# Re-spreading the per-quad routing chain over the attention head slots, moving the rank matmuls to the fourth batch of a quad, and giving them fp16 operands

A Trainium2 kernel in raw Bass, reviewed for correctness before it was run.

## The reference

~~~python
import numpy as np
import jax
import jax.numpy as jnp
def _softmax(x, axis=-1):
    return jax.nn.softmax(x, axis=axis)
def _gelu(x):
    return jax.nn.gelu(x, approximate=True)
def _silu(x):
    return jax.nn.silu(x)
def _sigmoid(x):
    return jax.nn.sigmoid(x)
def _layernorm(x, axis=-1, eps=1e-05):
    m = jnp.mean(x, axis=axis, keepdims=True)
    v = jnp.var(x, axis=axis, keepdims=True)
    return (x - m) / jnp.sqrt(v + eps)
def _scatter_add(tgt, idx, src, axis=0):
    return tgt.at[idx].add(src)
def _segment_sum(src, seg, n):
    return jax.ops.segment_sum(src, seg, n)
kernel_name = 'mk_flamingo_gated_d1_seqx_r4_fe80a8'
def setup_inputs(seed: int=0):
    np.random.seed(seed)
    _w = jnp.asarray
    def _rec_inputs():
        import jax
        import jax.numpy as jnp
        _rk = jax.random.key(seed)
        x = 0.002226 + 0.9996 * jax.random.normal(jax.random.fold_in(_rk, 1), (32, 112, 256), jnp.float32)
        _lenS = 112 - jax.random.randint(jax.random.fold_in(_rk, 7), (32,), 0, max(1, 112 // 4) + 1, jnp.int32)
        _lenS2 = 375 - jax.random.randint(jax.random.fold_in(_rk, 8), (32,), 0, max(1, 375 // 4) + 1, jnp.int32)
        _ctx_1024P = jax.random.normal(jax.random.fold_in(_rk, 11), (32, 16, 256), jnp.float32)
        _ctx_1024c = jax.random.dirichlet(jax.random.fold_in(_rk, 511), 0.3 * jnp.ones((16,), jnp.float32), (32, 375))
        _ctx_1024t = jnp.einsum('bsk,bkd->bsd', _ctx_1024c, _ctx_1024P)
        _ctx_1024t = _ctx_1024t * jax.lax.rsqrt(jnp.mean(jnp.square(_ctx_1024t)) + 1e-12) * 0.953939
        ctx_1024 = -7.10856e-05 + 0.999911 * (_ctx_1024t + 0.3 * jax.random.normal(jax.random.fold_in(_rk, 611), (32, 375, 256), jnp.float32))
        _validS = jnp.arange(112)[None, :] < _lenS[:, None]
        _validS2 = jnp.arange(375)[None, :] < _lenS2[:, None]
        _causal = jnp.tril(jnp.ones((112, 112), dtype=bool))
        mask_BxS2_bk0 = jnp.logical_not(jnp.broadcast_to(_validS2[:, :], (32, 375)))
        _g = jax.random.normal(jax.random.fold_in(_rk, 9001), (2, 1), jnp.float32)
        _g = jnp.sign(_g) * jnp.maximum(jnp.abs(_g), 1.0) + (_g == 0) * 1.0
        g_xattn = _g[0]
        g_ffn = _g[1]
        return (x, ctx_1024, mask_BxS2_bk0, g_xattn, g_ffn)
    x, ctx_1024, mask_BxS2_bk0, g_xattn, g_ffn = _rec_inputs()
    def _L0_xattn_setup():
        import jax, jax.numpy as jnp
        import numpy as np
        HEADS = 8
        DIM_HEAD = 64
        SCALE = DIM_HEAD ** (-0.5)
        LN_EPS = 1e-05
        NEG_INF = -1e+30
        def layernorm(x, gamma, beta):
            mu = jnp.mean(x, axis=-1, keepdims=True)
            var = jnp.var(x, axis=-1, keepdims=True)
            return (x - mu) * jax.lax.rsqrt(var + LN_EPS) * gamma + beta
        key = jax.random.key(seed)
        ks = jax.random.split(key, 8)
        b, f, n, d, inner = (8, 2048, 64, 256, HEADS * DIM_HEAD)
        x = jax.random.normal(ks[0], (b, f, d), dtype=jnp.float32)
        latents = jax.random.normal(ks[1], (b, n, d), dtype=jnp.float32)
        key_padding_mask = jax.random.randint(ks[2], (b, f), 0, 2) > 0
        s = 0.02
        return {'x': x, 'latents': latents, 'key_padding_mask': key_padding_mask, 'kv_gate': jnp.float32(-4.0), 'gamma_media': jnp.ones((d,), jnp.float32), 'beta_media': jnp.zeros((d,), jnp.float32), 'gamma_lat': jnp.ones((d,), jnp.float32), 'beta_lat': jnp.zeros((d,), jnp.float32), 'Wq': jax.random.normal(ks[3], (d, inner), jnp.float32) * s, 'Wk': jax.random.normal(ks[4], (d, inner), jnp.float32) * s, 'Wv': jax.random.normal(ks[5], (d, inner), jnp.float32) * s, 'Wout': jax.random.normal(ks[6], (inner, d), jnp.float32) * s}
    _L0_xattn_all = _L0_xattn_setup()
    _L0_xattn_in = {k: v for k, v in _L0_xattn_all.items() if k in ('kv_gate', 'gamma_media', 'beta_media', 'gamma_lat', 'beta_lat', 'Wq', 'Wk', 'Wv', 'Wout')}
    del _L0_xattn_all
    def _L0_ffn_setup():
        import jax, jax.numpy as jnp
        import numpy as np
        E, K = (8, 2)
        key = jax.random.key(seed)
        ks = jax.random.split(key, 5)
        B, S, H, I = (2, 256, 256, 1024)
        scale_h = 1.0 / np.sqrt(H)
        scale_i = 1.0 / np.sqrt(I)
        return {'hidden_states': jax.random.normal(ks[0], (B, S, H), jnp.float32), 'conf_w': jax.random.normal(ks[1], (E, H), jnp.float32) * 0.1 * scale_h, 'conf_b': jnp.zeros((E,), jnp.float32), 'gate_w': jax.random.normal(ks[2], (E, I, H), jnp.float32) * scale_h, 'up_w': jax.random.normal(ks[3], (E, I, H), jnp.float32) * scale_h, 'down_w': jax.random.normal(ks[4], (E, H, I), jnp.float32) * scale_i, 'wealth': jnp.ones((E,), jnp.float32)}
    _L0_ffn_all = _L0_ffn_setup()
    _L0_ffn_in = {k: v for k, v in _L0_ffn_all.items() if k in ('conf_w', 'conf_b', 'gate_w', 'up_w', 'down_w', 'wealth')}
    del _L0_ffn_all
    return {'x': x, 'ctx_1024': ctx_1024, 'mask_BxS2_bk0': mask_BxS2_bk0, 'g_xattn': g_xattn, 'g_ffn': g_ffn, 'L0_xattn_kv_gate': _L0_xattn_in['kv_gate'], 'L0_xattn_gamma_media': _L0_xattn_in['gamma_media'], 'L0_xattn_beta_media': _L0_xattn_in['beta_media'], 'L0_xattn_gamma_lat': _L0_xattn_in['gamma_lat'], 'L0_xattn_beta_lat': _L0_xattn_in['beta_lat'], 'L0_xattn_Wq': _L0_xattn_in['Wq'], 'L0_xattn_Wk': _L0_xattn_in['Wk'], 'L0_xattn_Wv': _L0_xattn_in['Wv'], 'L0_xattn_Wout': _L0_xattn_in['Wout'], 'L0_ffn_conf_w': _L0_ffn_in['conf_w'], 'L0_ffn_conf_b': _L0_ffn_in['conf_b'], 'L0_ffn_gate_w': _L0_ffn_in['gate_w'], 'L0_ffn_up_w': _L0_ffn_in['up_w'], 'L0_ffn_down_w': _L0_ffn_in['down_w'], 'L0_ffn_wealth': _L0_ffn_in['wealth']}
def reference(x, ctx_1024, mask_BxS2_bk0, g_xattn, g_ffn, L0_xattn_kv_gate, L0_xattn_gamma_media, L0_xattn_beta_media, L0_xattn_gamma_lat, L0_xattn_beta_lat, L0_xattn_Wq, L0_xattn_Wk, L0_xattn_Wv, L0_xattn_Wout, L0_ffn_conf_w, L0_ffn_conf_b, L0_ffn_gate_w, L0_ffn_up_w, L0_ffn_down_w, L0_ffn_wealth):
    import jax
    import jax.numpy as jnp
    def _L0_xattn_ref(x, latents, key_padding_mask, kv_gate, gamma_media, beta_media, gamma_lat, beta_lat, Wq, Wk, Wv, Wout):
        import jax, jax.numpy as jnp
        import numpy as np
        HEADS = 8
        DIM_HEAD = 64
        SCALE = DIM_HEAD ** (-0.5)
        LN_EPS = 1e-05
        NEG_INF = -1e+30
        def layernorm(x, gamma, beta):
            mu = jnp.mean(x, axis=-1, keepdims=True)
            var = jnp.var(x, axis=-1, keepdims=True)
            return (x - mu) * jax.lax.rsqrt(var + LN_EPS) * gamma + beta
        b, f, d = x.shape
        n = latents.shape[1]
        x = layernorm(x, gamma_media, beta_media)
        latents = layernorm(latents, gamma_lat, beta_lat)
        kv = jnp.concatenate((x, latents * kv_gate), axis=1)
        q = (latents @ Wq).reshape(b, n, HEADS, DIM_HEAD)
        k = (kv @ Wk).reshape(b, f + n, HEADS, DIM_HEAD)
        v = (kv @ Wv).reshape(b, f + n, HEADS, DIM_HEAD)
        sim = jnp.einsum('bqhd,bkhd->bhqk', q * SCALE, k)
        sim = sim - jax.lax.stop_gradient(jnp.max(sim, axis=-1, keepdims=True))
        valid_feat = ~key_padding_mask
        valid_full = jnp.concatenate((valid_feat, jnp.ones((b, n), dtype=bool)), axis=1)
        sim = jnp.where(valid_full[:, None, None, :], sim, NEG_INF)
        attn = jax.nn.softmax(sim, axis=-1)
        out = jnp.einsum('bhqk,bkhd->bqhd', attn, v).reshape(b, n, HEADS * DIM_HEAD)
        return out @ Wout
    def _L0_ffn_ref(hidden_states, conf_w, conf_b, gate_w, up_w, down_w, wealth):
        import jax, jax.numpy as jnp
        import numpy as np
        E, K = (8, 2)
        x = hidden_states
        confidences = jax.nn.sigmoid(jnp.einsum('bsh,eh->bse', x, conf_w) + conf_b)
        bids = confidences * wealth
        top_bids, selected_experts = jax.lax.top_k(bids, K)
        sorted_bids = -jnp.sort(-bids, axis=-1)
        payments = jnp.broadcast_to(sorted_bids[..., K:K + 1], top_bids.shape)
        routing_weights = jax.nn.softmax(top_bids, axis=-1)
        combine = jnp.sum(jax.nn.one_hot(selected_experts, E, dtype=x.dtype) * routing_weights[..., None], axis=2)
        def ffn(gw, uw, dw):
            g = jnp.einsum('bsh,ih->bsi', x, gw)
            u = jnp.einsum('bsh,ih->bsi', x, uw)
            return jnp.einsum('bsi,hi->bsh', jax.nn.silu(g) * u, dw)
        expert_out = jax.vmap(ffn)(gate_w, up_w, down_w)
        output = jnp.einsum('ebsh,bse->bsh', expert_out, combine)
        return output
    x = x + jnp.tanh(g_xattn[0]) * _L0_xattn_ref(ctx_1024, _layernorm(x, axis=-1), mask_BxS2_bk0, L0_xattn_kv_gate, L0_xattn_gamma_media, L0_xattn_beta_media, L0_xattn_gamma_lat, L0_xattn_beta_lat, L0_xattn_Wq, L0_xattn_Wk, L0_xattn_Wv, L0_xattn_Wout)
    x = x + jnp.tanh(g_ffn[0]) * _L0_ffn_ref(_layernorm(x, axis=-1), L0_ffn_conf_w, L0_ffn_conf_b, L0_ffn_gate_w, L0_ffn_up_w, L0_ffn_down_w, L0_ffn_wealth)
    return x
_drawn_inputs = setup_inputs
def setup_inputs(seed=0):
    import zlib
    import numpy as np
    out = dict(_drawn_inputs(seed))
    spreads = {'L0_xattn_gamma_media': (1.0, 0.6),
     'L0_xattn_beta_media': (0.0, 0.8),
     'L0_xattn_gamma_lat': (1.0, 0.6),
     'L0_xattn_beta_lat': (0.0, 0.535),
     'L0_ffn_conf_b': (0.0, 0.1),
     'L0_ffn_wealth': (1.0, 0.2)}
    factors = {'L0_xattn_Wq': 4.792, 'L0_xattn_Wk': 5.414}
    for name, (base, spread) in spreads.items():
        noise = np.random.default_rng([zlib.crc32(name.encode()), seed]).standard_normal(out[name].shape)
        drawn = base * np.exp(spread * noise) if base else spread * noise
        out[name] = jnp.asarray(drawn.astype(out[name].dtype))
    for name, factor in factors.items():
        out[name] = (out[name] * factor).astype(out[name].dtype)
    return out
~~~

## The kernel before

This version passed the check below.

Parts that the change does not touch are left out, as marked.

~~~python
from contextlib import ExitStack
import concourse.bass as bass
from concourse import mybir
F32 = mybir.dt.float32
F32R = mybir.dt.float32r
F16 = mybir.dt.float16
I32 = mybir.dt.int32
U8 = mybir.dt.uint8
ALU = mybir.AluOpType
ACT = mybir.ActivationFunctionType
AX = mybir.AxisListType
P = 128
B, S, D = 32, 112, 256
SC = 375
CJ, CP = 3, 125
KD = D // P
H, DH = 8, 64
INNER = H * DH
MB = INNER // P
NK = SC + S + 1
QC = NK
TC = NK + S
KC = 4
KR = NK // KC
E, I = 8, 1024
IB = I // P
SCALE = DH ** -0.5
EPS = 1e-5
NEG = -1e30
PQ, PZ, PK, PV_, NPIECE = 0, 2, 4, 4 + MB, 4 + MB + KC
PRO = 2 + NPIECE
QB = MB // 2
SLOT_PIECES = {0: [PQ, PQ + 1], 2: [PK, PK + 1], 3: [PK + 2], 4: [PK + 3, PV_], 5: [PV_ + 1], 6: [PV_ + 2], 7: [PV_ + 3]}
SLOTS = 3
LN_MAX = D ** 0.5
TOP = 2.0 ** 14
P_TOP = 2.0 ** 12
TOK = B * S
PAIRS = B // 2
PADT = -(-(2 * S + P - 1) // P)
CAP = TOK + PADT * P - 2 * S
NT = (2 * TOK + E * (P - 1)) // P
XROWS = E * CAP + P
XW = D + 2
WCOL = 3 * KD * I
WG, WU, WD = 0, KD * I, 2 * KD * I
WPB = B // E
WCH = WCOL // WPB
AHEAD = 4
assert AHEAD * P * E <= 2 * (TOK - 4 * S)
WLD, WAHEAD = 8, 2
ORDER = (0, 2, 3, 1, 4, 5, 6, 7)
QUADS = B // 4
RCHAIN = 20
QUAD_AT = {(1, 2): (0, 1), (1, 3): (2, 3), (1, 4): (4,), (1, 5): (5,), (1, 6): (6,), (1, 7): (7,),
           (2, 0): (8,), (2, 1): (9,), (2, 2): (10,), (2, 3): (11,), (2, 4): (12, 13),
           (3, 0): (16,), (3, 1): (17,), (3, 2): (18,), (3, 3): (19,), (3, 4): (20,)}
PAIR_AT = {(B - 1, 4): (0, 1, 2, 3), (B - 1, 5): (4, 5, 6), (B - 1, 6): (7, 8, 9), (B - 1, 7): (10, 11, 12, 13),
           (B, 3): (16, 17), (B, 4): (18, 19, 20),
           (B + 1, 2): (0, 1, 2, 3, 4), (B + 1, 3): (5, 6, 7, 8, 9), (B + 1, 4): (10, 11, 12, 13),
           (B + 1, 6): (16, 17), (B + 1, 7): (18, 19, 20)}
def build(nc, x, ctxt, mask, scal, lnw, wqkv, wout, confw, confbw, wffn, out):
    xs = nc.dram_tensor("routed_rows", (XROWS, XW), F32).ap()
    wsp = nc.dram_tensor("split_experts", (E, P, 2, WCOL), F32).ap()
    ctx = ExitStack()
    with ctx:
        def sem(name):
            return ctx.enter_context(nc.semaphore(name))
        def sb(name, shape, dt, stack=ctx):
            return stack.enter_context(nc.sbuf_tensor(name, shape, dt))
        def psum(name, shape, stack):
            return stack.enter_context(nc.psum_tensor(name, shape, F32))
        ident = sb("ident", [P, P], F32)
# ... lines 74 to 107 left out
        x1 = [sb(f"x1_{i}", [S, D], F32) for i in range(2)]
        filled = sb("filled", [S, E], F32)
        first_pref = sb("first_pref", [S, E], F32)
        tok_id = sb("tok_id", [S, 4], F32)
        zrow = sb("zrow", [S, 4, 2, XW], F32)
        lg = sb("lg", [S, 4, E], F32)
        ex = sb("ex", [S, 4, E], F32)
        bids = sb("bids", [S, 4, E], F32)
        tmp = sb("tmp", [S, 4, E], F32)
        top = sb("top", [S, 2, 4], F32)
        pick = sb("pick", [S, 4], F32)
        oh = sb("oh", [S, 2, 4, E], F32)
        both = sb("both", [S, 4, E], F32)
        gap = sb("gap", [S, 4], F32)
        gexp = sb("gexp", [S, 4], F32)
        w1 = sb("w1", [S, 4], F32)
        slot = sb("slot", [S, 4, E], F32)
        at_slot = sb("at_slot", [S, 2, 4, E], F32)
        slot_c = sb("slot_c", [S, 2, 4], F32)
        slot_i = sb("slot_i", [S, 2, 4], I32)
        pa = ExitStack()
        kT, v, qT = [None, None], [None, None], [None, None]
        kT[0] = sb("kT0", [P, 2, MB, NK], F16, pa)
        v[0] = sb("v0", [KR, 2, KC, INNER], F16, pa)
        qT[0] = sb("qT0", [P, 2, MB, P], F16, pa)
        zTs = [sb(f"zTs{i}", [P, 2, KD, TC], F16, pa) for i in range(2)]
        zT = sb("zT", [P, KD, TC], F32, pa)
        wr = sb("wr", [P, 4, KD * INNER], F32, pa)
        wparts = sb("wparts", [P, 2, WCH], F32R, pa)
        kT[1] = sb("kT1", [P, 2, MB, NK], F16, pa)
        v[1] = sb("v1", [KR, 2, KC, INNER], F16, pa)
        qT[1] = sb("qT1", [P, 2, MB, P], F16, pa)
        ws = sb("ws", [P, 2, 4, KD * INNER], F16, pa)
        lnv = sb("lnv", [P, 4, KD], F32, pa)
        lnkv = sb("lnkv", [P, 2, KD], F32, pa)
        confT = sb("confT", [P, KD, E], F32, pa)
        confb = sb("confb", [S, 2, E], F32, pa)
        ones = sb("ones", [P, P], F32, pa)
        lnsq = sb("lnsq", [P, 6, KD], F32, pa)
        sq = sb("sq", [P, 8], F32, pa)
        bound = sb("bound", [P, 5], F32, pa)
        small = sb("small", [P, 5], F32, pa)
        fit = sb("fit", [P, 5], F32, pa)
        held = sb("held", [P, 3], F32, pa)
        twice = sb("twice", [P, 2], F32, pa)
        undo = sb("undo", [P, 2], F32, pa)
        sim_undo = sb("sim_undo", [P, 1], F32, pa)
        earlier = sb("earlier", [S, S], F32, pa)
        iot = sb("iot", [P, 64], I32, pa)
        iot2 = sb("iot2", [1, 2, E, E], I32, pa)
        xc = [sb(f"xc{i}", [CP, CJ, D], F32, pa) for i in range(2)]
        xl = [sb(f"xl{i}", [S, D], F32, pa) for i in range(2)]
        xres = [sb(f"xres{i}", [S, D], F32, pa) for i in range(2)]
        mraw = [sb(f"mraw{i}", [S, SC], U8, pa) for i in range(2)]
        madd = [sb(f"madd{i}", [S, NK], F32, pa) for i in range(2)]
        bn = sb("bn", [P, 4, 6], F32, pa)
        mv = sb("mv", [P, 4, 2], F32, pa)
        rs = sb("rs", [P, 4], F32, pa)
        rs_t = sb("rs_t", [P, 4], F32, pa)
        shift = sb("shift", [P, 4], F32, pa)
        z = sb("z", [P, 4, D], F32, pa)
# ... lines 169 to 171 left out
        rsum = [sb(f"rsum{i}", [S, H], F32, pa) for i in range(2)]
        pT = [sb(f"pT{i}", [KR, 2, KC, P], F16, pa) for i in range(2)]
        rinv = sb("rinv", [S, H], F32, pa)
        ao = sb("ao", [S, INNER], F32, pa)
        aoT = sb("aoT", [P, 2, MB, S], F16, pa)
        bn1 = sb("bn1", [S, 6], F32, pa)
        mv1 = sb("mv1", [S, 2], F32, pa)
# ... lines 179 to 192 left out
        lg_P = tP[0:S, 480:480 + E]
        rank_P = ptP[1][0:S, :, S:S + E]
        tot_P = ptP[1][0:S, 0, S + E:S + 2 * E]
        pp.close()
        pa.close()
# ... lines 198 to 224 left out
        s_sim, s_max, s_exp, s_pt = sem("s_sim"), sem("s_max"), sem("s_exp"), sem("s_pt")
        s_pthi, s_ptlo, s_pv = sem("s_pthi"), sem("s_ptlo"), sem("s_pv")
        s_rinv, s_ao, s_aot, s_aohi, s_aolo, s_y, s_x1 = [sem(n) for n in (
            "s_rinv", "s_ao", "s_aot", "s_aohi", "s_aolo", "s_y", "s_x1")]
        s_bn1, s_mv1, s_rch1, s_rs1, s_z2, s_z2t, s_z2c, s_logit, s_lg = [sem(n) for n in (
            "s_bn1", "s_mv1", "s_rch1", "s_rs1", "s_z2", "s_z2t", "s_z2c", "s_logit", "s_lg")]
        s_rexp, s_route, s_oh, s_gexp, s_rank, s_slots, s_zcopy = [sem(n) for n in (
            "s_rexp", "s_route", "s_oh", "s_gexp", "s_rank", "s_slots", "s_zcopy")]
        s_scat = [sem(f"s_scat{i}") for i in range(2)]
        s_wst, s_whi, s_wlo, s_wput = sem("s_wst"), sem("s_whi"), sem("s_wlo"), sem("s_wput")
# ... lines 235 to 244 left out
        def apart(eng):
            eng.sem_inc(s_carry, 1)
        def holds(b, lo, hi):
            return lo <= b <= hi if isinstance(b, int) else True
        def seq(b, n):
# ... lines 250 to 256 left out
        def _(sp):
# ... lines 258 to 335 left out
            for n in range(SLOTS, E):
                last = sp.value_load(tile_end_i[0:1, n - SLOTS:n - SLOTS + 1], min_val=0, max_val=NT)
                sp.wait_ge(s_down, last + 1)
                apart(sp)
                load_expert(n)
# ... lines 341 to 343 left out
        def _(pool):
            nc.gpsimd.memset(ident[:, :], 0.0).then_inc(s_ident, 1)
            nc.gpsimd.memset(ones[:, :], 1.0).then_inc(s_ident, 1)
            nc.gpsimd.memset(minus_half[:, :], -0.5)
            for i in range(2):
# ... lines 349 to 404 left out
            def split_weights(b):
                pool.wait_ge(s_wst, 16 * (b + 1) if isinstance(b, int) else b * 16 + 16)
                need(pool, s_wput, b * 16)
                apart(pool)
# ... lines 409 to 506 left out
        def _(act):
# ... lines 508 to 521 left out
            for i in range(4):
                act.wait_ge(s_wld[i], 16)
                last = nc.scalar.activation(wsq[:, i, :], wr[:, i, :], ACT.Square, accum_out=sq[:, i:i + 1])
            last.then_inc(s_squares, 1)
            def weights_hi(i):
                act.wait_ge(s_fit, 1)
                nc.scalar.activation(ws[:, 0, i, :], wr[:, i, :], ACT.Copy, scale=fit[:, i:i + 1]).then_inc(s_wsplit, 1)
            def norm_rows(b, p, part):
                if part == 0:
                    act.wait_ge(s_rstd, b + 1)
                    need(act, s_piece, 0 if isinstance(b, int) and b == 0 else zseq(b - 1, KD - 1) + 1)
                    for i in range(2):
                        nc.scalar.activation(z[0:CP, i, :], xc[p][:, i, :], ACT.Identity, bias=shift[0:CP, i:i + 1], scale=rs[0:CP, i:i + 1])
                else:
                    nc.scalar.activation(z[0:CP, 2, :], xc[p][:, 2, :], ACT.Identity, bias=shift[0:CP, 2:3], scale=rs[0:CP, 2:3])
                    nc.scalar.activation(z[0:S, 3, :], xl[p][:, :], ACT.Identity, bias=shift[0:S, 3:4], scale=rs[0:S, 3:4]).then_inc(s_z, 1)
# ... lines 538 to 548 left out
            def piece_hi(b, p, n):
                act.wait_ge(s_piece, seq(b - 1, n) + 1)
                src = fP[n % 2]
                if n < PZ:
                    o, i = qT[p][:, 0, n * QB:(n + 1) * QB, 0:S], src[:, 0:QB * S].rearrange("p (m s) -> p m s", m=QB)
                elif n < PV_:
                    o, i = kT[p][:, 0, n - PK, :], src[:, 0:NK]
                else:
                    o, i = v[p][:, 0, n - PV_, :], src[0:KR, 0:INNER]
                nc.scalar.activation(o, i, ACT.Copy, scale=1.0 / TOP).then_inc(s_phi, 1)
# ... lines 559 to 564 left out
            def probs_hi(b, h):
                n = b * H + h
                act.wait_ge(s_pt, n + 1)
                need(act, s_pv, n - 1)
                nc.scalar.activation(pT[h % 2][:, 0, :, 0:S], ptP[h % 2][0:KR, :, 0:S], ACT.Copy, scale=P_TOP).then_inc(s_pthi, 1)
            def heads_out_hi(b):
                act.wait_ge(s_aot, b + 1)
# ... lines 572 to 586 left out
            def body(b, g, q):
                p = g % 2
                routing = holds(b, 5, B - 1)
                for h in range(H):
                    if h == 4 and holds(b, 1, B):
# ... lines 592 to 597 left out
                    if holds(b, 0, B - 2):
                        for n in SLOT_PIECES.get(h, []):
                            piece_hi(b + 1, 1 - p, n)
                    if h < 2 and holds(b, 1, B):
                        probs_hi(b - 1, H - 2 + h)
                    if h >= 2 and holds(b, 0, B - 1):
                        probs_hi(b, h - 2)
                    if holds(b, 0, B - 1):
                        exps(b, p, h)
                    if h == 7 and holds(b, 1, B):
                        norm2_out(b - 1)
                    if h in (5, 6) and holds(b, 0, B - 4):
                        norm_rows(b + 3, 1 - p, h - 5)
                    if h == 5 and holds(b, 4, B - 1):
                        copy_rows(b - 4, g, q - 1)
                    if h == 1 and g == 1 and routing:
                        route_exps(slice(0, 4), q * 4)
                    if h == 7 and g == 2 and routing:
                        route_gap(slice(0, 4), q - 1)
                    if isinstance(b, int) and b >= B - 1:
                        if (b, h) == (B - 1, 3):
                            route_exps(slice(0, 2), B - 2)
                        if (b, h) == (B, 1):
                            route_gap(slice(0, 2), QUADS - 1)
                            copy_rows(B - 4, 0, QUADS - 1)
                            copy_rows(B - 3, 1, QUADS - 1)
                        if (b, h) == (B, 5):
                            copy_rows(B - 2, 2, QUADS - 1)
                        if (b, h) == (B + 1, 1):
                            route_exps(slice(2, 4), B)
                            copy_rows(B - 1, 3, QUADS - 1)
                        if (b, h) == (B + 1, 5):
                            route_gap(slice(2, 4), QUADS)
            for part in range(2):
                norm_rows(0, 0, part)
# ... lines 633 to 640 left out
            for n in range(NPIECE):
                if n == PZ:
                    rows_out(1)
                    rows_hi(1, 1)
                elif n != PZ + 1:
                    piece_hi(0, 0, n)
            for part in range(2):
# ... lines 648 to 688 left out
        def _(dve):
# ... lines 690 to 721 left out
            def piece_lo(b, p, n):
                dve.wait_ge(s_phi, seq(b - 1, n) + 1)
                src = fP[n % 2]
                if n < PZ:
                    half = slice(n * QB, (n + 1) * QB)
                    o, hi, i = qT[p][:, 1, half, 0:S], qT[p][:, 0, half, 0:S], src[:, 0:QB * S].rearrange("p (m s) -> p m s", m=QB)
                elif n < PV_:
                    o, hi, i = kT[p][:, 1, n - PK, :], kT[p][:, 0, n - PK, :], src[:, 0:NK]
                else:
                    o, hi, i = v[p][:, 1, n - PV_, :], v[p][:, 0, n - PV_, :], src[0:KR, 0:INNER]
                nc.vector.scalar_tensor_tensor(out=o, in0=i, scalar=1.0 / TOP, in1=hi, op0=ALU.mult, op1=ALU.subtract).then_inc(s_plo, 1)
            def masked_max(b, p, h):
                n = b * H + h
# ... lines 735 to 741 left out
            def probs_lo(b, h):
                n = b * H + h
                dve.wait_ge(s_pthi, n + 1)
                nc.vector.scalar_tensor_tensor(out=pT[h % 2][:, 1, :, 0:S], in0=ptP[h % 2][0:KR, :, 0:S], scalar=P_TOP,
                                               in1=pT[h % 2][:, 0, :, 0:S], op0=ALU.mult, op1=ALU.subtract).then_inc(s_ptlo, 1)
# ... lines 747 to 777 left out
                return ap.unsqueeze(1).to_broadcast([S, rows.stop - rows.start, E])
            def per_batch(ap, rows):
                return ap.unsqueeze(2).to_broadcast([S, rows.stop - rows.start, E])
            chain = [0]
            def after_last(n):
                need(dve, s_route, n * RCHAIN + chain[0])
            def link(ins):
                chain[0] += 1
                ins.then_inc(s_route, 1)
            def route(n, rows, step):
                if step < 14:
                    choose(n, rows, step)
                elif step < 18:
                    weigh_choice(n, rows, step)
                else:
                    place(n, rows, step)
            def choose(n, rows, step):
                if step == 0:
                    chain[0] = 0
                    dve.wait_ge(s_rexp, n + 1)
                    link(nc.vector.tensor_scalar(tmp[:, rows, :], ex[:, rows, :], 1.0, None, ALU.add))
                    return
                after_last(n)
                c, m = (0, step - 3) if step < 8 else (1, step - 9)
                if step == 1:
                    link(nc.vector.reciprocal(bids[:, rows, :], tmp[:, rows, :]))
                elif step == 2:
                    link(nc.vector.tensor_tensor(bids[:, rows, :], bids[:, rows, :], per_expert(confb[:, 1, :], rows), ALU.mult))
                elif step == 8:
                    link(nc.vector.scalar_tensor_tensor(out=bids[:, rows, :], in0=oh[:, 0, rows, :], scalar=-3.0e38, in1=bids[:, rows, :],
                                                        op0=ALU.mult, op1=ALU.add))
                elif m == 0:
                    link(nc.vector.tensor_reduce(top[:, c, rows], bids[:, rows, :], AX.X, ALU.max))
                elif m == 1:
                    link(nc.vector.tensor_tensor(tmp[:, rows, :], bids[:, rows, :], per_batch(top[:, c, rows], rows), ALU.is_equal))
                elif m == 2:
                    link(nc.vector.tensor_tensor(tmp[:, rows, :], tmp[:, rows, :], per_expert(first_pref[:, :], rows), ALU.mult))
                elif m == 3:
                    link(nc.vector.tensor_reduce(pick[:, rows], tmp[:, rows, :], AX.X, ALU.max))
                else:
                    link(nc.vector.tensor_tensor(oh[:, c, rows, :], per_expert(first_pref[:, :], rows), per_batch(pick[:, rows], rows), ALU.is_equal))
                if step == 13:
                    after_last(n)
                    nc.vector.tensor_tensor(gap[:, rows], top[:, 1, rows], top[:, 0, rows], ALU.subtract)
                    nc.vector.tensor_tensor(both[:, rows, :], oh[:, 0, rows, :], oh[:, 1, rows, :], ALU.add).then_inc(s_oh, 1)
            def route_rank(n, rows):
                dve.wait_ge(s_rank, n + 1)
                link(nc.vector.tensor_tensor(slot[:, rows, :], rank_P[:, rows, :], per_expert(filled[:, :], rows), ALU.add))
                after_last(n)
                link(nc.vector.tensor_tensor(filled[:, :], filled[:, :], tot_P, ALU.add))
            def weigh_choice(n, rows, step):
                if step == 16:
                    dve.wait_ge(s_gexp, n + 1)
                    link(nc.vector.tensor_scalar(w1[:, rows], gexp[:, rows], 1.0, None, ALU.add))
                else:
                    after_last(n)
                    link(nc.vector.reciprocal(w1[:, rows], w1[:, rows]))
            def place(n, rows, step):
                after_last(n)
                width = rows.stop - rows.start
                if step == 18:
                    for half in range(2):
                        if rows.start <= half * 2 < rows.stop:
                            need(dve, s_scat[half], (QUADS - 1 if rows.stop - rows.start == 2 else n) * 64)
                    nc.vector.tensor_scalar(zrow[:, rows, 0, D + 1:D + 2], w1[:, rows].unsqueeze(2), gates[0:S, 1:2], None, ALU.mult)
                    nc.vector.scalar_tensor_tensor(out=zrow[:, rows, 1, D + 1:D + 2], in0=w1[:, rows].unsqueeze(2), scalar=gates[0:S, 1:2],
                                                   in1=gexp[:, rows].unsqueeze(2), op0=ALU.mult, op1=ALU.mult)
                    nc.vector.tensor_copy(zrow[:, rows, :, D:D + 1].bitcast(I32).rearrange("p g c w -> p g (c w)"),
                                          tok_id[:, rows].unsqueeze(2).to_broadcast([S, width, 2]))
                    link(nc.vector.tensor_tensor(at_slot[:, :, rows, :], oh[:, :, rows, :],
                                                 slot[:, rows, :].unsqueeze(1).to_broadcast([S, 2, width, E]), ALU.mult))
                elif step == 19:
                    if width == 4:
                        nc.vector.tensor_scalar(tok_id[:, :], tok_id[:, :], float(4 * S), None, ALU.add)
                    link(nc.vector.tensor_reduce(slot_c[:, :, rows], at_slot[:, :, rows, :], AX.X, ALU.add))
                    assert chain[0] == RCHAIN, chain[0]
                else:
                    nc.vector.tensor_copy(slot_i[:, :, rows], slot_c[:, :, rows]).then_inc(s_slots, 1)
            def over(ap):
                return ap.unsqueeze(1).to_broadcast([1, E, E])
            def count_rows():
                tlink(nc.vector.tensor_tensor(counts[:, :], filled[0:1, :], reg_off[:, :], ALU.subtract))
            def order_experts():
                need(dve, s_route, (QUADS - 1) * RCHAIN)
                count_rows()
                tlink(nc.vector.scalar_tensor_tensor(out=key[:, :], in0=counts[0:1, :], scalar=float(E), in1=first_pref[0:1, :],
# ... lines 864 to 869 left out
                tlink(nc.vector.tensor_copy(order_i[:, :], order_f[:, :]))
                tlink(nc.vector.tensor_tensor(placed[:, :, :], at_place[:, :, :], over(reg_off[:, :]), ALU.mult))
                tlink(nc.vector.tensor_reduce(region[:, 0:E], placed[:, :, :], AX.X, ALU.add))
                tlink(nc.vector.tensor_scalar(first_f[:, :], turn[:, 0:AHEAD], float(P), region[:, 0:1], ALU.mult, ALU.add))
                nc.vector.tensor_copy(first_i[:, :], first_f[:, :]).then_inc(s_order, 1)
            def pad_rows():
                nc.vector.tensor_copy(pad_row_i[:, :], filled[0:1, :]).then_inc(s_padr, 1)
            tchain = [0]
            def tlink(ins):
                tchain[0] += 1
                ins.then_inc(s_tabch, 1)
                dve.wait_ge(s_tabch, tchain[0])
            def body(b, g, q):
                p = g % 2
                routing = holds(b, 5, B - 1)
                for h in range(H):
                    if h == 3 and holds(b, 1, B):
                        heads_out(b - 1, 1 - p)
                    if holds(b, 0, B - 1):
                        masked_max(b, p, h)
                    if h == 2 and holds(b, 1, B):
                        sums_inverse(b - 1, 1 - p)
                    if routing and (g, h) in QUAD_AT:
                        for step in QUAD_AT[(g, h)]:
                            route(q - 1, slice(0, 4), step)
                    if h == 1 and holds(b, 2, B + 1):
                        logits(b - 2, (g - 2) % 4)
                    if h == 1 and holds(b, 0, B - 3):
                        latents_out(b + 2)
                    if holds(b, 0, B - 2):
                        for n in SLOT_PIECES.get(h, []):
                            piece_lo(b + 1, 1 - p, n)
                    if h == 4 and holds(b, 1, B):
                        heads_out_lo(b - 1)
                    if h == 6 and holds(b, 1, B):
                        norm2(b - 1, (g - 1) % 4)
                    if h == 5 and g == 2 and routing:
                        dve.wait_ge(s_pthi, b * H + (h - 1))
                        route_rank(q - 1, slice(0, 4))
                    if isinstance(b, int) and (b, h) == (B, 3):
                        route_rank(QUADS - 1, slice(0, 2))
                        need(dve, s_route, (QUADS - 1) * RCHAIN + chain[0])
                        pad_rows()
                    if isinstance(b, int) and (b, h) == (B + 1, 5):
                        route_rank(QUADS, slice(2, 4))
                    if isinstance(b, int) and (b, h) in PAIR_AT:
                        for step in PAIR_AT[(b, h)]:
                            route(QUADS - 1 + (b == B + 1), slice(2, 4) if b == B + 1 else slice(0, 2), step)
                    if h < 2 and holds(b, 1, B):
                        probs_lo(b - 1, H - 2 + h)
                    if h >= 2 and holds(b, 0, B - 1):
# ... lines 921 to 956 left out
            slink(7, nc.vector.reciprocal(undo[:, :], twice[:, :]))
            nc.vector.tensor_scalar(sim_undo[:, :], undo[:, 0:1], -SCALE, None, ALU.mult)
            dve.wait_ge(s_gate, 1)
            nc.vector.tensor_scalar(gates[:, 0:1], gates[:, 0:1], undo[:, 1:2], None, ALU.mult).then_inc(s_fit, 1)
            weights_lo(0)
            dve.wait_ge(s_fit, 3)
            latents_out(0)
            weights_lo(1).then_inc(s_wready, 1)
            weights_lo(2)
            weights_lo(3).then_inc(s_wready, 1)
            norm_stats(2, 0)
            dve.wait_ge(s_const, 1)
            for n in range(NPIECE):
                if n == PZ:
                    latents_out(1)
                elif n != PZ + 1:
                    piece_lo(0, 0, n)
            for b in range(B + 2):
                body(b, b % 4, b // 4)
            def tile_lo(t, q):
                dve.wait_ge(s_xthi, t + 1)
                nc.vector.tensor_tensor(xT[q][:, 1, :, :], xP[:, :, :], xT[q][:, 0, :, :].bitcast(F32), ALU.subtract).then_inc(s_xtlo, 1)
            def gated(t, i):
                dve.wait_ge(s_silu, t * 2 + (i + 1))
                need(dve, s_at, (t - 1) * 2 + (i + 1))
# ... lines 982 to 1026 left out
            for t in range(59, NT + 1):
                step(t, t % 4)
        @block.tensor
        def _(pe):
            PARTS = [(0, 0), (0, 1), (1, 0)]
            def product(o, lhs, rhs, blocks):
                todo = [(k, a, c) for k in range(blocks) for a, c in PARTS]
                for n, (k, a, c) in enumerate(todo):
                    last = nc.tensor.matmul(o, lhs(k, a), rhs(k, c), start=n == 0, stop=n == len(todo) - 1)
                return last
            def weight(i):
                return ws[:, :, i, :].rearrange("p h (k c) -> p h k c", k=KD)
# ... lines 1039 to 1041 left out
            def rows_T(b):
                pe.wait_ge(s_z, b + 1)
                for k in range(KD):
                    bank_free(zseq(b, k))
                    for i in range(CJ):
                        nc.tensor.transpose(fP[k][:, i * CP:(i + 1) * CP], z[0:CP, i, k * P:(k + 1) * P], ident[0:CP, 0:CP])
                    nc.tensor.transpose(fP[k][:, SC:SC + S], z[0:S, 3, k * P:(k + 1) * P], ident[0:S, 0:S]).then_inc(s_piece, 1)
            def piece(b, p, n):
                if n == PQ:
# ... lines 1051 to 1053 left out
                if n < PZ:
                    for m in range(QB):
                        c = (n * QB + m) * P
                        last = product(o[:, m * S:(m + 1) * S], lambda k, a: weight(0)[:, a, k, c:c + P],
                                       lambda k, a: zTs[p][:, a, k, QC:QC + S], KD)
                elif n < PV_:
                    m = n - PK
                    last = product(o[:, 0:NK], lambda k, a: weight(1)[:, a, k, m * P:(m + 1) * P],
                                   lambda k, a: zTs[p][:, a, k, 0:NK], KD)
                else:
                    c = n - PV_
                    last = product(o[:, 0:INNER], lambda k, a: zTs[p][:, a, k, c * KR:c * KR + P],
                                   lambda k, a: weight(2)[:, a, k, :], KD)
                last.then_inc(s_piece, 1)
            def sims(b, p, h):
                n = b * H + h
                pe.wait_ge(s_plo, seq(b - 1, PK + h // 2) + 1)
                need(pe, s_max, n)
                for t, (a, c) in enumerate(PARTS):
                    for i in range(2):
                        r = slice(i * DH, (i + 1) * DH)
                        last = nc.tensor.matmul(simP[i][:, 0:NK], qT[p][r, a, h // 2, :], kT[p][r, c, h // 2, :],
                                                start=t == 0, stop=t == len(PARTS) - 1)
                        if t == len(PARTS) - 1:
                            last.then_inc(s_sim, 1)
            def probs_T(b, h):
                n = b * H + h
                pe.wait_ge(s_exp, n + 1)
                need(pe, s_ptlo, n - 1)
                for c in range(KC):
                    last = nc.tensor.transpose(ptP[h % 2][0:KR, c, 0:S], pr[h % 2][:, c * KR:(c + 1) * KR], ident[0:S, 0:S])
                last.then_inc(s_pt, 1)
            def values(b, p, h):
                n = b * H + h
# ... lines 1088 to 1093 left out
            def heads_T(b):
                pe.wait_ge(s_ao, b + 1)
                need(pe, s_z2c, b)
                for m in range(MB):
                    last = nc.tensor.transpose(aoT_P[:, m, :], ao[:, m * P:(m + 1) * P], ident[0:S, 0:S])
                last.then_inc(s_aot, 1)
            def out_proj(b):
                pe.wait_ge(s_aolo, b + 1)
                wo = ws[:, :, 3, :].rearrange("p h (m d) -> p h m d", m=MB)
                product(y_P, lambda k, a: aoT[:, a, k, :], lambda k, a: wo[:, a, k, :], MB).then_inc(s_y, 1)
            def norm2_T(b, g):
                pe.wait_ge(s_z2, b + 1)
                for k in range(KD):
                    last = nc.tensor.transpose(z2T_P[:, k, :], z2[g][:, k * P:(k + 1) * P], ident[0:S, 0:S])
                last.then_inc(s_z2t, 1)
            def confidences(b):
                pe.wait_ge(s_z2c, b + 1)
                need(pe, s_lg, b)
                for k in range(KD):
                    last = nc.tensor.matmul(lg_P, z2T[:, k, :], confT[:, k, :], start=k == 0, stop=k == KD - 1)
                last.then_inc(s_logit, 1)
            def ranks(n, lo, hi, busy):
                pe.wait_ge(s_oh, n + 1)
                pe.wait_ge(s_ptlo, busy)
                nc.tensor.matmul(rank_P[:, lo:hi, :], earlier[:, :], both[:, lo:hi, :], start=True, stop=False)
                for g in range(1, hi - lo):
                    nc.tensor.matmul(rank_P[:, lo + g:hi, :], ones[0:S, 0:S], both[:, lo:hi - g, :], start=False, stop=g == hi - lo - 1)
                for g in range(lo, hi):
                    last = nc.tensor.matmul(tot_P, ones[0:S, 0:S], both[:, g, :], start=g == lo, stop=g == hi - 1)
                last.then_inc(s_rank, 1)
            def body(b, g, q):
                p = g % 2
                for h in range(H):
                    if h % 2 == 0 and holds(b, 0, B - 1):
                        sims(b, p, h)
                    if h == 4 and holds(b, 1, B):
                        heads_T(b - 1)
                    if h == 1 and holds(b, 0, B - 3):
                        rows_T(b + 2)
                    if holds(b, 0, B - 2):
                        for n in SLOT_PIECES.get(h, []):
                            piece(b + 1, 1 - p, n)
                    if h == 5 and holds(b, 1, B):
                        out_proj(b - 1)
                    if h == 7 and holds(b, 1, B):
                        norm2_T(b - 1, (g - 1) % 4)
                    if h < 2 and holds(b, 1, B):
                        probs_T(b - 1, H - 2 + h)
                    if h == 5 and g == 2 and holds(b, 5, B - 1):
                        ranks(q - 1, 0, 4, b * H + 2)
                    if isinstance(b, int) and (b, h) == (B, 3):
                        ranks(QUADS - 1, 0, 2, B * H)
                    if isinstance(b, int) and (b, h) == (B + 1, 5):
                        ranks(QUADS, 2, 4, B * H)
                    if h >= 2 and holds(b, 0, B - 1):
                        probs_T(b, h - 2)
                    if h < 3 and holds(b, 1, B):
                        values(b - 1, 1 - p, H - 3 + h)
                    if h >= 3 and holds(b, 0, B - 1):
                        values(b, p, h - 3)
                    if h == 0 and holds(b, 2, B + 1):
                        confidences(b - 2)
            pe.wait_ge(s_const, 1)
            pe.wait_ge(s_squares, 1)
            nc.tensor.matmul(simP[0][:, 0:8], ones[:, :], sq[:, :], start=True, stop=True).then_inc(s_bound, 1)
            rows_T(0)
            pe.wait_ge(s_wready, 1)
            for n in range(NPIECE):
                if n == PZ:
                    rows_T(1)
                elif n != PZ + 1:
                    if n == PV_:
                        pe.wait_ge(s_wready, 2)
# ... lines 1167 to 1169 left out
            def tile_T(t, k):
                pe.wait_ge(s_xt[k], t // 4 * 16 + 16 if isinstance(t, int) else (t - k) * 4 + 16)
                need(pe, s_xtlo, t)
                for i in range(KD):
                    last = nc.tensor.transpose(xP[:, i, :], xt[k][:, i * P:(i + 1) * P], ident[:, :])
                last.then_inc(s_xtp, 1)
            def weights_of(slot_, a, off, n):
                return W2[:, bass.ds(slot_, 1), a, off:off + n].rearrange("p s c -> p (s c)")
            def gate_up(t, q, i, slot_):
# ... lines 1179 to 1181 left out
                for o, w in ((gP[i], WG), (uP[i], WU)):
                    last = product(o[:, :], lambda k, a: xT[q][:, a, k, :],
                                   lambda k, a: weights_of(slot_, a, w + k * I + i * 512, 512), KD)
                last.then_inc(s_gu, 1)
            def act_T(t, i):
                pe.wait_ge(s_act, t * 2 + (i + 1))
                need(pe, s_atlo, (t - 1) * 2 + (i + 1))
                for m in range(IB // 2):
                    last = nc.tensor.transpose(aP[i][:, m, :], act_h[i][:, m * P:(m + 1) * P], ident[:, :])
                last.then_inc(s_at, 1)
            def down(t, q, slot_):
                pe.wait_ge(s_atlo, t * 2 + 2)
# ... lines 1194 to 1196 left out
            def expert_of(t):
                ap = t_exp_i[0:1, t:t + 1] if isinstance(t, int) else t_exp_i[0:1, bass.ds(t, 1)]
                return pe.value_load(ap, min_val=0, max_val=E - 1)
            def weights_there(e, parts):
# ... lines 1201 to 1218 left out
            def steps(last_e, turns):
                last_slot = None if last_e is None else last_e % SLOTS
                for t, k in turns:
                    e = slot_ = None
# ... lines 1223 to 1235 left out
def kernel(**inputs):
# ... lines 1237 to 1259 left out
    aps = {k: nc.dram_tensor(k, w.shape, mybir.dt.from_np(w.dtype), kind="ExternalInput").ap() for k, w in data.items()}
    out = nc.dram_tensor("out", (TOK + P, D), F32, kind="ExternalOutput").ap()
# ... lines 1262 to 1265 left out
~~~

## The change

The routing chain of each group of four batches is spread more evenly over the head slots. Short steps go between a head's maximum, its projection pieces and its later work, so that the vector engine's dependent waits overlap other work. The rank step becomes an ordinary step 14 of the chain, and its matmuls move to head 1 of the fourth batch, with a tensor-engine wait that protects the shared PSUM bank. The 0/1 operands of the rank matmuls become fp16, which is exact and cheaper than fp32. The last full quad gets its own shorter table, so that the first pair can start right after it.

~~~diff
--- before.py
+++ after.py
@@ -51,15 +51,17 @@
 WLD, WAHEAD = 8, 2
 ORDER = (0, 2, 3, 1, 4, 5, 6, 7)
 QUADS = B // 4
 RCHAIN = 20
-QUAD_AT = {(1, 2): (0, 1), (1, 3): (2, 3), (1, 4): (4,), (1, 5): (5,), (1, 6): (6,), (1, 7): (7,),
-           (2, 0): (8,), (2, 1): (9,), (2, 2): (10,), (2, 3): (11,), (2, 4): (12, 13),
-           (3, 0): (16,), (3, 1): (17,), (3, 2): (18,), (3, 3): (19,), (3, 4): (20,)}
-PAIR_AT = {(B - 1, 4): (0, 1, 2, 3), (B - 1, 5): (4, 5, 6), (B - 1, 6): (7, 8, 9), (B - 1, 7): (10, 11, 12, 13),
-           (B, 3): (16, 17), (B, 4): (18, 19, 20),
+QUAD_AT = {(1, 2): (1, 1, 0), (1, 4): (0, 1, 0), (1, 5): (0, 0, 2), (1, 6): (1, 0, 0), (1, 7): (1, 0, 0),
+           (2, 2): (1, 1, 0), (2, 4): (0, 1, 0), (2, 5): (0, 0, 2), (2, 6): (1, 0, 0), (2, 7): (1, 0, 0),
+           (3, 2): (1, 1, 0), (3, 4): (0, 1, 0), (3, 5): (0, 0, 2), (3, 6): (1, 0, 0)}
+LAST_QUAD_AT = {(3, 2): (1, 1, 0), (3, 3): (2, 0, 0), (3, 4): (1, 1, 0)}
+QUAD_STEPS = {1: 0, 2: 7, 3: 14}
+PAIR_AT = {(B - 1, 5): (0, 1, 2, 3), (B - 1, 6): (4, 5, 6, 7, 8), (B - 1, 7): (9, 10, 11, 12, 13),
+           (B, 3): (15, 16), (B, 4): (17, 18, 19),
            (B + 1, 2): (0, 1, 2, 3, 4), (B + 1, 3): (5, 6, 7, 8, 9), (B + 1, 4): (10, 11, 12, 13),
-           (B + 1, 6): (16, 17), (B + 1, 7): (18, 19, 20)}
+           (B + 1, 6): (15, 16), (B + 1, 7): (17, 18, 19)}
 def build(nc, x, ctxt, mask, scal, lnw, wqkv, wout, confw, confbw, wffn, out):
     xs = nc.dram_tensor("routed_rows", (XROWS, XW), F32).ap()
     wsp = nc.dram_tensor("split_experts", (E, P, 2, WCOL), F32).ap()
     ctx = ExitStack()
@@ -116,9 +118,9 @@
         tmp = sb("tmp", [S, 4, E], F32)
         top = sb("top", [S, 2, 4], F32)
         pick = sb("pick", [S, 4], F32)
         oh = sb("oh", [S, 2, 4, E], F32)
-        both = sb("both", [S, 4, E], F32)
+        both = sb("both", [S, 4, E], F16)
         gap = sb("gap", [S, 4], F32)
         gexp = sb("gexp", [S, 4], F32)
         w1 = sb("w1", [S, 4], F32)
         slot = sb("slot", [S, 4, E], F32)
@@ -152,8 +154,10 @@
         twice = sb("twice", [P, 2], F32, pa)
         undo = sb("undo", [P, 2], F32, pa)
         sim_undo = sb("sim_undo", [P, 1], F32, pa)
         earlier = sb("earlier", [S, S], F32, pa)
+        earlier_h = sb("earlier_h", [S, S], F16, pa)
+        ones_h = sb("ones_h", [S, S], F16, pa)
         iot = sb("iot", [P, 64], I32, pa)
         iot2 = sb("iot2", [1, 2, E, E], I32, pa)
         xc = [sb(f"xc{i}", [CP, CJ, D], F32, pa) for i in range(2)]
         xl = [sb(f"xl{i}", [S, D], F32, pa) for i in range(2)]
@@ -611,9 +615,9 @@
                     if h == 5 and holds(b, 4, B - 1):
                         copy_rows(b - 4, g, q - 1)
                     if h == 1 and g == 1 and routing:
                         route_exps(slice(0, 4), q * 4)
-                    if h == 7 and g == 2 and routing:
+                    if h == 1 and g == 3 and routing:
                         route_gap(slice(0, 4), q - 1)
                     if isinstance(b, int) and b >= B - 1:
                         if (b, h) == (B - 1, 3):
                             route_exps(slice(0, 2), B - 2)
@@ -786,9 +790,11 @@
                 ins.then_inc(s_route, 1)
             def route(n, rows, step):
                 if step < 14:
                     choose(n, rows, step)
-                elif step < 18:
+                elif step == 14:
+                    route_rank(n, rows)
+                elif step < 17:
                     weigh_choice(n, rows, step)
                 else:
                     place(n, rows, step)
             def choose(n, rows, step):
@@ -825,18 +831,18 @@
                 link(nc.vector.tensor_tensor(slot[:, rows, :], rank_P[:, rows, :], per_expert(filled[:, :], rows), ALU.add))
                 after_last(n)
                 link(nc.vector.tensor_tensor(filled[:, :], filled[:, :], tot_P, ALU.add))
             def weigh_choice(n, rows, step):
-                if step == 16:
+                if step == 15:
                     dve.wait_ge(s_gexp, n + 1)
                     link(nc.vector.tensor_scalar(w1[:, rows], gexp[:, rows], 1.0, None, ALU.add))
                 else:
                     after_last(n)
                     link(nc.vector.reciprocal(w1[:, rows], w1[:, rows]))
             def place(n, rows, step):
                 after_last(n)
                 width = rows.stop - rows.start
-                if step == 18:
+                if step == 17:
                     for half in range(2):
                         if rows.start <= half * 2 < rows.stop:
                             need(dve, s_scat[half], (QUADS - 1 if rows.stop - rows.start == 2 else n) * 64)
                     nc.vector.tensor_scalar(zrow[:, rows, 0, D + 1:D + 2], w1[:, rows].unsqueeze(2), gates[0:S, 1:2], None, ALU.mult)
@@ -845,9 +851,9 @@
                     nc.vector.tensor_copy(zrow[:, rows, :, D:D + 1].bitcast(I32).rearrange("p g c w -> p g (c w)"),
                                           tok_id[:, rows].unsqueeze(2).to_broadcast([S, width, 2]))
                     link(nc.vector.tensor_tensor(at_slot[:, :, rows, :], oh[:, :, rows, :],
                                                  slot[:, rows, :].unsqueeze(1).to_broadcast([S, 2, width, E]), ALU.mult))
-                elif step == 19:
+                elif step == 18:
                     if width == 4:
                         nc.vector.tensor_scalar(tok_id[:, :], tok_id[:, :], float(4 * S), None, ALU.add)
                     link(nc.vector.tensor_reduce(slot_c[:, :, rows], at_slot[:, :, rows, :], AX.X, ALU.add))
                     assert chain[0] == RCHAIN, chain[0]
@@ -878,35 +884,44 @@
             def tlink(ins):
                 tchain[0] += 1
                 ins.then_inc(s_tabch, 1)
                 dve.wait_ge(s_tabch, tchain[0])
+            todo = [0]
             def body(b, g, q):
                 p = g % 2
                 routing = holds(b, 5, B - 1)
+                if routing and g > 0:
+                    todo[0] = QUAD_STEPS[g]
                 for h in range(H):
+                    def route_some(point):
+                        at = LAST_QUAD_AT if b == B - 1 else QUAD_AT
+                        if routing and (g, h) in at:
+                            for _ in range(at[(g, h)][point]):
+                                route(q - 1, slice(0, 4), todo[0])
+                                todo[0] += 1
                     if h == 3 and holds(b, 1, B):
                         heads_out(b - 1, 1 - p)
                     if holds(b, 0, B - 1):
                         masked_max(b, p, h)
                     if h == 2 and holds(b, 1, B):
                         sums_inverse(b - 1, 1 - p)
-                    if routing and (g, h) in QUAD_AT:
-                        for step in QUAD_AT[(g, h)]:
-                            route(q - 1, slice(0, 4), step)
                     if h == 1 and holds(b, 2, B + 1):
                         logits(b - 2, (g - 2) % 4)
                     if h == 1 and holds(b, 0, B - 3):
                         latents_out(b + 2)
+                    route_some(0)
                     if holds(b, 0, B - 2):
                         for n in SLOT_PIECES.get(h, []):
                             piece_lo(b + 1, 1 - p, n)
+                            if n == SLOT_PIECES[h][0]:
+                                route_some(1)
+                    else:
+                        route_some(1)
                     if h == 4 and holds(b, 1, B):
                         heads_out_lo(b - 1)
                     if h == 6 and holds(b, 1, B):
                         norm2(b - 1, (g - 1) % 4)
-                    if h == 5 and g == 2 and routing:
-                        dve.wait_ge(s_pthi, b * H + (h - 1))
-                        route_rank(q - 1, slice(0, 4))
+                    route_some(2)
                     if isinstance(b, int) and (b, h) == (B, 3):
                         route_rank(QUADS - 1, slice(0, 2))
                         need(dve, s_route, (QUADS - 1) * RCHAIN + chain[0])
                         pad_rows()
@@ -965,8 +980,10 @@
             weights_lo(2)
             weights_lo(3).then_inc(s_wready, 1)
             norm_stats(2, 0)
             dve.wait_ge(s_const, 1)
+            nc.vector.tensor_copy(earlier_h[:, :], earlier[:, :])
+            nc.vector.memset(ones_h[:, :], 1.0)
             for n in range(NPIECE):
                 if n == PZ:
                     latents_out(1)
                 elif n != PZ + 1:
@@ -1114,13 +1131,13 @@
                 last.then_inc(s_logit, 1)
             def ranks(n, lo, hi, busy):
                 pe.wait_ge(s_oh, n + 1)
                 pe.wait_ge(s_ptlo, busy)
-                nc.tensor.matmul(rank_P[:, lo:hi, :], earlier[:, :], both[:, lo:hi, :], start=True, stop=False)
+                nc.tensor.matmul(rank_P[:, lo:hi, :], earlier_h[:, :], both[:, lo:hi, :], start=True, stop=False)
                 for g in range(1, hi - lo):
-                    nc.tensor.matmul(rank_P[:, lo + g:hi, :], ones[0:S, 0:S], both[:, lo:hi - g, :], start=False, stop=g == hi - lo - 1)
+                    nc.tensor.matmul(rank_P[:, lo + g:hi, :], ones_h[:, :], both[:, lo:hi - g, :], start=False, stop=g == hi - lo - 1)
                 for g in range(lo, hi):
-                    last = nc.tensor.matmul(tot_P, ones[0:S, 0:S], both[:, g, :], start=g == lo, stop=g == hi - 1)
+                    last = nc.tensor.matmul(tot_P, ones_h[:, :], both[:, g, :], start=g == lo, stop=g == hi - 1)
                 last.then_inc(s_rank, 1)
             def body(b, g, q):
                 p = g % 2
                 for h in range(H):
@@ -1136,16 +1153,18 @@
                     if h == 5 and holds(b, 1, B):
                         out_proj(b - 1)
                     if h == 7 and holds(b, 1, B):
                         norm2_T(b - 1, (g - 1) % 4)
+                    if h == 1 and g == 3 and holds(b, 5, B - 1):
+                        ranks(q - 1, 0, 4, (b - 1) * H + 6)
                     if h < 2 and holds(b, 1, B):
                         probs_T(b - 1, H - 2 + h)
-                    if h == 5 and g == 2 and holds(b, 5, B - 1):
-                        ranks(q - 1, 0, 4, b * H + 2)
                     if isinstance(b, int) and (b, h) == (B, 3):
                         ranks(QUADS - 1, 0, 2, B * H)
                     if isinstance(b, int) and (b, h) == (B + 1, 5):
                         ranks(QUADS, 2, 4, B * H)
+                    if h == 3 and g == 3 and holds(b, 5, B - 1):
+                        pe.wait_ge(s_route, (q - 1) * RCHAIN + 16)
                     if h >= 2 and holds(b, 0, B - 1):
                         probs_T(b, h - 2)
                     if h < 3 and holds(b, 1, B):
                         values(b - 1, 1 - p, H - 3 + h)
~~~

## The check

The check is the build for the chip, then a run in the instruction-level simulator with its race detector on. The run must end, and the outputs must be finite and agree with the reference within bounds. The ways it can end:

A. it passes
B. a data race: two accesses to the same memory (SBUF, PSUM or DRAM) that nothing orders, a PSUM bank conflict among them
C. a semaphore race: a wait that different increments can meet, or an increment or clear that is not ordered with a wait and can change what the wait sees
D. deadlock or hang: instructions wait on each other for ever, whether the build finds the cycle, the simulator stops, or the run times out
E. NaN or inf turns up in an output or on the way
F. wrong values: finite, but they differ from the reference by more than the check allows
G. a read of memory that was never written or still holds another tile's data, or an access out of bounds
H. the build refuses the kernel: no space, an operand or instruction that the hardware rules do not allow, or a check of the builder such as low-precision accumulation
I. the chip stops the program with an error

## The review, before the run

**Shared PSUM bank `ptP[1]` (highest risk).** `rank_P` and `tot_P` are spare columns of the bank that holds odd-head transposes. The PSUM page of the Trainium skill says that two engines in one bank and quadrant collide even at different columns, so every access must be ordered.
- At (g=3, h=1) `ranks` runs before `probs_T(b - 1, 7)`. The last odd head was (b-1, 5). Its low half is finished once `s_ptlo` reaches (b-1)*8+6, which is the `busy` value passed. `probs_lo` itself waits for `s_pthi`, so ScalarE's read is finished too.
- `probs_T(b - 1, 7)` then writes columns 0:S and leaves the rank columns alone. The ranks are not accumulated again, so cleared written-bits do no harm. The old order also put a transpose after the ranks.
- VectorE reads the ranks at h=2, after its own `probs_lo(b - 1, 7)` at h=1. That call waited for ScalarE's read of the same head.
- The next writer is `probs_T(b, 1)` at h=3. It is held by `pe.wait_ge(s_route, (q - 1) * RCHAIN + 16)`. Steps 0–13 give 14 links and `route_rank` gives 15 and 16, so 16 covers both reads. ScalarE's next read follows that transpose.

**Chain counts.**
- Links are 14 + 2 + 2 (steps 15, 16) + 1 (17) + 1 (18) = 20, which meets the assertion. Step 19 increments `s_slots`.
- `QUAD_AT` holds 2+1+2+1+1 = 7 steps for g=1, 7 for g=2 and 2+1+2+1 = 6 for g=3. These match `QUAD_STEPS` 0, 7, 14.
- `LAST_QUAD_AT` holds 6. Its middle point at b=31 is reached through the `else`, since that batch has no pieces. Every other middle point is at h=2 or h=4, where pieces exist.
- The last quad ends at (31, 4), and the pair resets `chain` at (31, 5).
- `PAIR_AT` skips step 14 and calls `route_rank` directly, before steps 15 and 16.

**Deadlock.**
- PE (b,1) waits for `s_oh`, from step 13 at (b-1, 7).
- VectorE (b,2) waits for `s_rank`, from PE (b,1), and for `s_gexp`, from ScalarE (b,1).
- PE (b,3) waits for VectorE (b,2). Before that wait, PE has issued sims for heads 2 and 3 and piece PK+2, whose bank needs only PK's low half. VectorE produces that half between steps 14 and 15. No cycle.
- Slots are now published at (3,6), before that head's pieces. The second-half scatter already needed the g=3 `copy_rows` at ScalarE (3,5), so a Pool wait this late is not new.
- `order_experts` waits for 140 links. These are reached at (31, 4) instead of (31, 3). Its call site is not shown.

**Reuse.**
- `both` is rewritten after step 14 of the previous quad waited for `s_rank`. `gap` is rewritten after step 15 waited for `s_gexp`.
- `ex` is overwritten after ScalarE's own `route_gap` waited for `s_oh`. At the end that is (31,1) before `route_exps` at (31,3).
- `oh`, `slot` and `w1` stay on VectorE behind `after_last`.
- `zrow` and `slot_i` still wait for `s_scat`.

**New constants.** `earlier_h` is copied after `dve.wait_ge(s_const, 1)`, the only gate PE had for `earlier`. PE sees both new tiles through `s_oh`, incremented by a later instruction on the in-order VectorE. The kernel already publishes `gap` that way.

**Space and aliasing.** The first-phase block grows by 448 bytes per partition. The visible tiles of that block come to about 126 KB, below the 144 KiB that three expert slots take afterwards. If `W2` starts the second phase, the new tiles lie in the same slot as `ones` and `earlier`, which had the same late reader. The load waits are hidden.

**Numerics and build.** Operands are 0 or 1, products are exact, and sums accumulate in fp32 PSUM. Both matmul operands are fp16. The elementwise add into fp16 resembles existing fp16 outputs.

The least trusted place is the `ptP[1]` hand-over between (3,1) and (3,3). The hidden Pool order and load waits come next.

A 85%, B 5%, C 1%, D 4%, E 1%, F 2%, G 1%, H 1%, I 0%

Forecast: A

## The result

The version passed the check. It also gave the right result on a Trainium2 chip.

## An earlier try

An earlier version of this change failed with a data race:

~~~text
PsumBankConflict: PSUM bank conflict (core 0): Activation READ(ptP1) and the earlier PE WRITE(ptP1) both use PSUM bank 3, partitions 0-31, and nothing orders them: the earlier instruction is PE instruction #1855 and engine Activation is only synchronized with PE instructions through #1847. Two engines may not access one 2048-byte PSUM bank within the same 32-partition quadrant at the same time, reads included and whether or not their bytes overlap (here partitions 0-111 on PE and 0-121 on Activation): the bank is one single-ported RAM per partition and the hardware does not arbitrate. On trn2 the NEFF runs to completion and NRT reports TRAINIUM_NC_ERROR_TYPE_PSUM_COLLISION (NRT_EXEC_COMPLETED_WITH_ERR, code 1004), a colliding read can return corrupted data and a colliding Activation or DVE write is mostly dropped; measured for every pairing of a PE write, an Activation read or write and a DVE read or write in one block, clean across quadrants and across banks. Order the two with a semaphore wait, or put them on different banks. (neuron-cc's scheduler fences such pairs, in a pass concourse does not run; Tile serializes the accesses to each PSUM bank.)
[cut]
~~~

From that version to this one:

~~~diff
--- before.py
+++ after.py
@@ -1148,26 +1148,28 @@
                     if h == 1 and holds(b, 0, B - 3):
                         rows_T(b + 2)
                     if holds(b, 0, B - 2):
                         for n in SLOT_PIECES.get(h, []):
                             piece(b + 1, 1 - p, n)
                     if h == 5 and holds(b, 1, B):
                         out_proj(b - 1)
                     if h == 7 and holds(b, 1, B):
                         norm2_T(b - 1, (g - 1) % 4)
+                    if h == 1 and g == 3 and holds(b, 5, B - 1):
+                        ranks(q - 1, 0, 4, (b - 1) * H + 6)
                     if h < 2 and holds(b, 1, B):
                         probs_T(b - 1, H - 2 + h)
-                    if h == 1 and g == 3 and holds(b, 5, B - 1):
-                        ranks(q - 1, 0, 4, (b - 1) * H + 6)
                     if isinstance(b, int) and (b, h) == (B, 3):
                         ranks(QUADS - 1, 0, 2, B * H)
                     if isinstance(b, int) and (b, h) == (B + 1, 5):
                         ranks(QUADS, 2, 4, B * H)
+                    if h == 3 and g == 3 and holds(b, 5, B - 1):
+                        pe.wait_ge(s_route, (q - 1) * RCHAIN + 16)
                     if h >= 2 and holds(b, 0, B - 1):
                         probs_T(b, h - 2)
                     if h < 3 and holds(b, 1, B):
                         values(b - 1, 1 - p, H - 3 + h)
                     if h >= 3 and holds(b, 0, B - 1):
                         values(b, p, h - 3)
                     if h == 0 and holds(b, 2, B + 1):
                         confidences(b - 2)
             pe.wait_ge(s_const, 1)
~~~

## Which parts matter

Each of these was run through the same check:

- the change without its part at lines 902 to 969 (from `if h == 4 and holds(b, 1, B):`) of the kernel before: read memory that it had not written, or went out of bounds ("RuntimeError: Attempt to read data for sbuf tensor pick (id: 55) accessed memory that's uninitialized")
- the change without its part at lines 1118 to 1148 (from `nc.tensor.matmul(rank_P[:, lo:hi, :], earlier[:, :], both[:, lo:hi, :]`) of the kernel before: was refused by the build ("AssertionError: matmul: lhsT has dtype dt.float32 and rhs dt.float16; when either input is float32 or float32r both must have the same dtype (the compiler back end fails NEFF generation with NCC_IBIR034 "Mixing of 32-bit and non-32-bit Matmult inputs not supported"); tensor_copy one operand into a tile of the other's dtype /   line 1046, in build: @block.tensor /   line 1186, in _: body(b, b % 4, b // 4)")

## Why

The riskiest place is bank `ptP[1]`. Odd-head transposes write it, ScalarE and VectorE read them back, and `rank_P` and `tot_P` are spare columns of the same bank.

**ScalarE against the rank matmuls.** At (g=3, h=1) the tensor engine now issues `ranks(q - 1, 0, 4, (b - 1) * H + 6)` and then `probs_T(b - 1, 7)`. ScalarE reads head 7 in `probs_hi` after `act.wait_ge(s_pt, n + 1)`. The last transpose makes that increment, so it stands behind the rank matmuls too.

The earlier try had the two calls the other way round. The increment then came before the matmuls, and ScalarE could read while they wrote. The tool reported exactly this pair: an Activation read of `ptP1`, partitions 0-121 (`KR` = 488/4 = 122), against a PE write on 0-111 (`S` = 112).

**The rank matmuls against head 5.** `pe.wait_ge(s_ptlo, busy)` with (b-1)*8+6 waits for head 5's low half, and `probs_lo` had waited for ScalarE's high half. The `s_oh` wait alone would be too early: step 13 stands at (2,7) before that slot's `probs_lo`. The waits of `values`, left out, may give the order as well, since `values(b - 1, 1 - p, 5)` is issued at (3,0). Not run.

**VectorE against the next transpose.** `route_rank` now runs at (3,2), after `probs_lo(b - 1, 7)` at (3,1). So the `s_ptlo` wait in `probs_T(b, 1)` no longer covers it. In the old order the same wait in the next transpose into that bank, `probs_T(b, 5)` at (2,7), covered it, because `route_rank` at (2,5) came before that slot's `probs_lo`.

The new `pe.wait_ge(s_route, (q - 1) * RCHAIN + 16)` restores the order. Steps 0-13 give 14 links and `route_rank` two. With 15 the transpose could pass the read of `tot_P`. At b = 31 there are no pieces, and no other printed wait gives this order. For earlier batches `bank_free`, left out, may already give it.

The earlier try lacked this wait as well, but its report names ScalarE, so no run tests the wait alone.

**No cycle.** In tensor-engine order, `ranks` at (b,1) and the head-2 scores at (b,2) precede the wait at (b,3). As far as the printed waits show, VectorE's step 14 at (b,2) needs only earlier things. In an ordinary quad link 18 comes at (3,4), after `masked_max(b, p, 4)`. Waiting for 18 would probably hang, since those scores are issued at (b,4). Not run; the waits of `masked_max` are left out.

**The step counter.** The tables give 7, 7 and 6 steps, matching `QUAD_STEPS`. The run without the part from line 902 loses `route_some(2)`. Batch 5 then runs steps 0-4 only, and batch 6 starts at step 7, which reads `pick`. Step 6 is what first writes `pick`, so the report of uninitialised `pick` fits.

**Operands.** `both` in fp16 needs `earlier_h` and `ones_h`: with the old tensor-engine part the build refused the mix. Entries of 0 and 1 are exact in fp16, and PSUM sums in fp32.

Not settled: both left-out parts bundle several edits and show only their first failure. The run from line 902 also dropped the filling of the fp16 constants and kept the old `route_rank` call at (2,5), and the tensor-engine run stopped before the position of `ranks` mattered. The code filling `earlier` is left out.

## On a chip

The Trainium2 run gave the right result, so the simulator's pass was borne out there, but nothing shown gives its timing or how many runs were made. The PSUM page of the Trainium skill says that a colliding read near the edge of the overlap can return wrong data without an error. The ordering therefore rests on the waits in the code more than on a clean run.

## The review in hindsight

The forecast was right, and the deciding step was the walk through `ptP[1]`: `ranks` before `probs_T(b - 1, 7)`, VectorE's reads at h=2, then the wait for 16 links before `probs_T(b, 1)`. The count of 14 plus 2 is correct. The place it trusted least is where the earlier try failed.

There is one real gap. The pair that decided the earlier try, `probs_hi(b - 1, 7)` on ScalarE against the rank matmuls, is never named. The review does say that `ranks` runs before `probs_T(b - 1, 7)`, but it adds only that the transpose leaves the rank columns alone, that cleared written-bits do no harm, and that "The old order also put a transpose after the ranks." What makes this safe is that `s_pt` is incremented behind the matmuls, and that sentence is missing. Disjoint columns alone would not have helped.

The statement that the bank of piece PK+2 "needs only PK's low half" rests on `bank_free`, which is left out. The space estimate likewise could not be closed from the printed code; the build closed it.

## What to carry to other kernels

When small matmuls borrow spare columns of a PSUM bank, order every engine's access to the whole bank. The PSUM page of the Trainium skill says that disjoint columns still collide. Check whether the semaphore that releases a reader is incremented before or after the extra writes: swapping two calls on one engine can move writes past the increment that was meant to cover them, as the earlier try showed. When steps are taken from a running counter, check that every point in the table is really called, because one missing point can shift or skip later steps and leave their inputs unwritten.
